# A change to a kernel

A Trainium2 kernel in raw Bass. Each change is traced through the code before it is run; then its result is given, and at the end why.

## The inputs

From the reference program:

~~~python
kernel_name = 'mk_vit_tower_d1_tok_img256_r4_731083'
~~~

The reference program's inputs, by name, type and shape:

~~~text
x: float32 [64, 1, 224, 224]
L0_tok_weight: float32 [1600, 64]
L0_tok_bias: float32 [64]
L0_attn_w_qkv: float32 [192, 64]
L0_attn_b_qkv: float32 [192]
L0_attn_w_proj: float32 [64, 64]
L0_attn_b_proj: float32 [64]
L0_attn_scale: float32 []
L0_attn_riem_scale: float32 []
L0_attn_grassman_scale: float32 []
L0_attn_bn_gamma: float32 [24]
L0_attn_bn_beta: float32 [24]
L0_attn_bn_mean: float32 [24]
L0_attn_bn_var: float32 [24]
L0_attn_conv_w: float32 [8, 24]
L0_attn_conv_b: float32 [8]
L0_ffn_router_w1: float32 [64, 32]
L0_ffn_router_b1: float32 [32]
L0_ffn_router_w2: float32 [32, 6]
L0_ffn_router_b2: float32 [6]
L0_ffn_expert_w1: float32 [6, 64, 64]
L0_ffn_expert_b1: float32 [6, 64]
L0_ffn_expert_w2: float32 [6, 64, 64]
L0_ffn_expert_b2: float32 [6, 64]
L0_ffn_expert_w3: float32 [6, 64, 64]
L0_ffn_expert_b3: float32 [6, 64]
~~~

## The kernel

This version passes the check below. Parts that the changes do not touch are left out, as marked.

~~~python
from contextlib import ExitStack
import concourse.bass as bass
from concourse import mybir
B, IMG = 64, 224
PH, PW, SH, SW = 64, 25, 64, 12
NH = (IMG - PH) // SH + 1
NW = (IMG - PW) // SW + 1
N = NH * NW
C, H = 64, 8
D = C // H
E, RH = 6, 32
EPS = 1e-5
PAIRS = B // 2
COLS = PAIRS * N
GROUPS = 4
GP = PAIRS // GROUPS
GN = GP * N
NC4 = 4
NI = 8
QB = (N + NI - 1) // NI
HI = H * NI
QM = (QB + 1) * NI
XW = SW * (NW - 1) + PW + 1
SP = GP // 2
SN = SP * N
STEPS = 2 * GROUPS
STRIPS = SP * NH
PER = NW + 2
PHASES = SW // 2
RAWS, ROWS = 4, 3
# ... lines 31 to 34 left out
TT = 2 * N
T2 = PAIRS // 2
BP = PAIRS // 2
BT = T2 // 2
# ... lines 39 to 44 stand in the diff
def _columns():
    at, where = 0, {}
    for name, n in [("tok", WO * C), ("vec", 32),
                    ("ident", 128), ("eye64", 64), ("center", 128), ("avg", 128), ("headmask", H), ("eye8", D * D),
                    ("wq", 128), ("wk", 128), ("wv_a", C), ("wv_b", C),
                    ("conv", 3 * HI), ("wproj", 128), ("wr1", 2 * RH), ("wr2", 2 * E), ("b3", 128), ("erow", EW),
                    ("w1", 3 * 128), ("w2", 3 * 128), ("w3", 3 * C)]:
# ... lines 52 to 59 left out
def vit_tower_kernel(nc, x, wpack, out):
# ... lines 61 to 66 left out
    with ExitStack() as ctx:
# ... lines 68 to 70 left out
        bank = [PS[:, 512 * i:512 * (i + 1)] for i in range(8)]
# ... lines 72 to 74 left out
        def w(name, rows=128):
            a, b = COL[name]
            return W[0:rows, a:b]
        def vec(name, rows=128, n=1):
            a = COL["vec"][0] + VEC[name]
            return W[0:rows, a:a + n]
        ident = w("ident")
        h_sb = sb("h", [128, COLS])
        q_sb = sb("q", [128, COLS + 8])
        k_sb = sb("k", [128, COLS])
        n_sb = sb("normed", [128, COLS])
        KBD = sb("kbd", [128, PAIRS * 2 * N])
        VBD = sb("vbd", [128, PAIRS * H // 2 * 2 * VW])
# ... lines 88 to 90 left out
        rstd = sb("rstd", [128, 2 * GN])
        convw = sb("convw", [2 * HI, 3 * HI])
        mixc = sb("mixc", [2 * HI, 16])
# ... lines 94 to 103 left out
        vbd = VBD[:, :].rearrange("p (c y g d) -> p c y g d", y=3, g=2, d=D)
# ... lines 105 to 109 left out
        at = [0]
        def part(b, n):
            a = at[0]
            at[0] += n
            assert at[0] <= (RAWS * XG, ROWS * 2 * RG + PAD)[b], at[0]
            return pixels_sb[b][:, a:a + n]
# ... lines 116 to 121 stand in the diff
        small = part(0, 256)
        linv = part(0, 4 * D * D)
        ik = part(0, 2 * D * D)
        iqk = part(0, 4 * D * D)
        zcols = part(0, D * BP)
        prods = part(0, D // 2 * 4 * D * D)
        mmat = part(0, 4 * D * D)
        bdm = part(0, BP * 128)
        at[0] = 0
# ... lines 131 to 134 left out
        at[0] = 0
# ... lines 136 to 139 left out
        rmaxc = [part(1, 8) for _ in range(2)]
        raw_heads = [part(1, 4 * N) for _ in range(2)]
        rh = part(1, GN)
        lg = part(1, GN)
        whl = part(1, T2 * 2 * EW)
        NR = 2 * E * BT
        rt = [part(1, NR) for _ in range(7)]
        r1 = [part(1, 2 * BT) for _ in range(4)]
# ... lines 148 to 156 stand in the diff
            rh_mm rh_done lg_mm lg_done lt_mm route route_exp wt_mm wt_done
            erows_done l1 h1a_done h1b_done l2 h2_done spread scaled third summed outt_done out_tr tiles_out stored
# ... lines 159 to 164 stand in the diff
            if u < 6:
                return bank[4]
            return bank[(4, 7)[q] if u < 9 else (4, 0, 1)[(2 * u + q) % 3]]
        def router_bank(b):
# ... lines 169 to 171 left out
        def slot(buf, g):
            return buf[:, (g % 2) * GN:(g % 2 + 1) * GN]
        def strips_in(queue, e, half):
            if e >= RAWS:
                queue.wait_ge(S[f"even{half}"], e - RAWS + 1)
                queue.wait_ge(S[f"odd{half}"], e - RAWS + 1)
            dst = raw(e, half).rearrange("p (a c) -> p a c", a=STRIPS)
            b0 = half * PAIRS + e * SP
            for i in range(NH):
                src = x[b0:b0 + SP, 0, i * SH:i * SH + PH, 0:XW].rearrange("b r c -> r b c")
                queue.dma_start(dst[:, i:STRIPS:NH, 0:XW], src).then_inc(S[f"pix{half}_{e}"], 16)
        def to_phases(eng, copy, e, half, par):
            eng.wait_ge(S[f"pix{half}_{e}"], 16 * NH)
            eng.wait_ge(S["raw_pads"], 1)
            if e >= ROWS:
                eng.wait_ge(S["embed"], e - ROWS + 1)
            src = raw(e, half).rearrange("p (a j u t) -> p t u a j", a=STRIPS, j=PER, u=PHASES)[:, par]
            copy(phases(e, half)[64 * par:64 * par + 64], src).then_inc(S[("even", "odd")[par] + str(half)], 1)
        @block.sync
        def _(sp):
            b = COL["vec"][1]
            sp.dma_start(W[:, 0:b], wpack[:, 0:b]).then_inc(S["w_embed"], 16)
            for e in range(STEPS):
                strips_in(sp, e, 0)
                if e == 2:
                    sp.dma_start(W[:, b:NCOLS], wpack[:, b:NCOLS]).then_inc(S["w_rest"], 16)
            for g in range(GROUPS):
                sp.wait_ge(S["tiles_out"], g + 1)
                tiles = osb[0:TT, g * 4 * 2 * C:(g + 1) * 4 * 2 * C].rearrange("p (t h c) -> p h t c", h=2, c=C)
                for half in range(2):
                    r0 = half * COLS + g * GN
                    sp.dma_start(outf[r0:r0 + GN, :].rearrange("(t p) c -> p t c", p=TT),
                                 tiles[:, half]).then_inc(S["stored"], 16)
            sp.wait_ge(S["stored"], 16 * 2 * GROUPS)
        @block.gpsimd
        def _(pool):
            pool.memset(pixels_sb[0][:, :].rearrange("p (a c) -> p a c", c=PER * SW)[:, :, XW:], 0.0).then_inc(S["raw_pads"], 1)
            pool.memset(wr2[:, :], 0.0).then_inc(S["zero_wr2"], 1)
            pool.memset(VBD[:, :], 0.0).then_inc(S["zero_vbd"], 1)
            for u in range(2):
                pool.memset(pr[u][:, :], 0.0).then_inc(S["pads"], 1)
            pool.memset(q_sb[:, COLS:COLS + 8], 0.0).then_inc(S["pads"], 1)
            pool.memset(ones[:, :], 0.0).then_inc(S["pads"], 1)
            pool.wait_ge(S["pads"], 4)
            for half in range(2):
                pool.memset(ones[64 * half:64 * half + N, :].rearrange("p (y g d) -> p y g d", y=3, g=2)[:, 0:3:2, half, :],
                            1.0).then_inc(S["pads"], 1)
            pool.wait_ge(S["pads"], 6)
# ... lines 220 to 236 stand in the diff
                for k, src in enumerate((q_sb, k_sb)):
                    pool.tensor_copy(atop.rearrange("p (n a k) -> p a n k", n=D, k=2)[:, :, :, k],
                                     src[:, b * 2 * GN:(b + 1) * 2 * GN].rearrange("p (a n) -> p a n", n=N)[:, :, 0:D])\
                        .then_inc(S["atop_cp"], 1)
                pool.wait_ge(S["atop_cp"], 2 * b + 2)
                for g in (2 * b, 2 * b + 1):
                    pool.tensor_copy(kbd[:, g * GP:(g + 1) * GP, 0, :],
                                     k_sb[:, gcols(g)].rearrange("p (a n) -> p a n", n=N)).then_inc(S["kbd_k"], 1)
            def block_queries(s, u, wait):
# ... lines 246 to 248 left out
                pool.tensor_tensor(qbd[u][:, :].rearrange("p (c h i) -> p c h i", c=QB, h=H),
                                   qv.unsqueeze(2).to_broadcast([128, QB, H, NI]),
                                   w("headmask").unsqueeze(1).unsqueeze(3).to_broadcast([128, QB, H, NI]),
                                   ALU.mult).then_inc(S["qbd_ready"], 1)
            def second_products():
# ... lines 254 to 259 left out
                for j in range(J):
                    pool.tensor_tensor(prods[:, j * 256:(j + 1) * 256].rearrange("p (h c a) -> p h c a", h=4, c=D),
                                       iqv[:, :, j, :].unsqueeze(3).to_broadcast([128, 4, D, D]),
                                       ikv[:, :, j, :].unsqueeze(2).to_broadcast([128, 4, D, D]),
                                       ALU.mult).then_inc(S["mstep"], 1)
                pool.wait_ge(S["mstep"], done + J)
                pool.tensor_tensor(prods[:, 0:512], prods[:, 0:512], prods[:, 512:1024], ALU.add).then_inc(S["mstep"], 1)
                pool.wait_ge(S["mstep"], done + 1 + J)
                pool.tensor_tensor(mmat.rearrange("p (c h a) -> p h c a", c=D, h=4),
                                   prods[:, 0:256].rearrange("p (h c a) -> p h c a", h=4, c=D),
                                   prods[:, 256:512].rearrange("p (h c a) -> p h c a", h=4, c=D),
                                   ALU.add).then_inc(S["mstep"], 1)
            def second_blocks():
# ... lines 273 to 276 left out
                for g in range(2):
                    for half in range(2):
                        r = slice(64 * half, 64 * half + 64)
                        dst = bdm[r, g * GP * 128:(g + 1) * GP * 128].rearrange("p (a c) -> p a c", c=128)
                        pool.tensor_tensor(dst[:, :, 64 * half:64 * half + 64].rearrange("p a (h c) -> p a h c", c=D),
# ... lines 282 to 288 stand in the diff
            for s in range(2):
                block_queries(s, s, False)
            for s in range(2, 10):
                block_queries(s, s % 2, True)
            for q in range(2):
                for place in range(2):
                    half = place if q == 0 else 1 - place
                    pool.tensor_copy(erows[:, :].rearrange("p (j q h c) -> p j q h c", j=3, q=2, h=2)[:, :, q, place, :],
                                     w("erow", 2 * EW).rearrange("p (h j q) -> p h j q", h=2, q=2)[:, half, :, q].unsqueeze(2)
                                     .to_broadcast([2 * EW, 3, C])).then_inc(S["erows_done"], 1)
# ... lines 299 to 310 left out
        def _(act):
            def squares_ln(g, first_bank, tag=""):
                act.wait_ge(S[f"cen{tag}_mm"], g + 1)
                if g >= 2:
                    act.wait_ge(S[f"var{tag}_mm"], g - 1)
                nc.scalar.activation(slot(sq, g), bank[first_bank + g % 2][:, 0:GN], ACT.Square).then_inc(S[f"sq{tag}_done"], 1)
            def std_ln(g, first_bank, tag=""):
                act.wait_ge(S[f"var{tag}_mm"], g + 1)
                if g >= 2:
                    act.wait_ge(S[f"xn{tag}_done"], g - 1)
                nc.scalar.activation(slot(rstd, g), bank[first_bank + g % 2][:, 0:GN], ACT.Ln,
                                     bias=vec("eps")).then_inc(S[f"ln{tag}_done"], 1)
                act.wait_ge(S[f"ln{tag}_done"], g + 1)
                nc.scalar.activation(slot(rstd, g), slot(rstd, g), ACT.Exp, scale=-0.5).then_inc(S[f"std{tag}_done"], 1)
            def logarithms():
                nc.scalar.preload_act_table_set("natural_log_exp_and_others")
            def fold_weights():
# ... lines 328 to 333 left out
                nc.scalar.activation(b2e[:, :], bank[5][:, 3 * C:3 * C + 6], ACT.Copy).then_inc(S["folded"], 1)
                nc.scalar.activation(br[:, :], bank[5][:, 3 * C + 6:3 * C + 8], ACT.Copy).then_inc(S["folded"], 1)
                act.wait_ge(S["zero_wr2"], 1)
                for r in range(2):
                    rows = slice(64 * r, 64 * r + 64)
                    nc.scalar.activation(wr2[rows, 64 * r:64 * r + 2 * E], bank[5][rows, 3 * C + 8:3 * C + 8 + 2 * E],
                                         ACT.Copy).then_inc(S["folded"], 1)
# ... lines 341 to 344 left out
            def gelu(g):
                act.wait_ge(S["embed"], 2 * g + 2)
                nc.scalar.activation(h_sb[:, gcols(g)], bank[g % 2][:, 0:GN], ACT.Gelu,
                                     bias=vec("tok_bias")).then_inc(S["gelu_done"], 1)
            def fold_projection():
                act.wait_ge(S["folded_mm"], 2)
                nc.scalar.activation(w("wproj"), bank[0][:, 0:128], ACT.Copy).then_inc(S["folded_wp"], 1)
                nc.scalar.activation(vec("bproj"), bank[0][:, 128:129], ACT.Identity, bias=vec("bproj")).then_inc(S["folded_wp"], 1)
            def q_and_k(g):
                act.wait_ge(S["q_mm"], g + 1)
                nc.scalar.activation(q_sb[:, gcols(g)], bank[6][:, 0:GN], ACT.Identity,
                                     bias=vec("bq")).then_inc(S["q_done"], 1)
                act.wait_ge(S["k_mm"], g + 1)
                nc.scalar.activation(k_sb[:, gcols(g)], bank[7][:, 0:GN], ACT.Identity,
                                     bias=vec("bk")).then_inc(S["k_done"], 1)
            def tokens(t):
                act.wait_ge(S["tok_tr"], t + 1)
# ... lines 362 to 372 stand in the diff
                nc.scalar.activation(small[:, 32:64], small[:, 0:32], ACT.Ln).then_inc(S["pivot_ln"], 1)
                act.wait_ge(S["pivot_ln"], b + 1)
                nc.scalar.activation(small[:, 32:64], small[:, 32:64], ACT.Exp, scale=-0.5).then_inc(S["roots_done"], 1)
            def grass_keys(b):
                for g in (2 * b, 2 * b + 1):
                    act.wait_ge(S["kp_mm"], g + 1)
                    nc.scalar.activation(kbd[:, g * GP:(g + 1) * GP, 1, :],
                                         bank[4 + 2 * b + g % 2][:, 0:GN].rearrange("p (a n) -> p a n", n=N),
                                         ACT.Copy).then_inc(S["kp_done"], 1)
# ... lines 382 to 384 left out
            nc.scalar.activation(mixc[0:HI, 0:3], vec("var_0", HI, 3), ACT.Sqrt, bias=vec("eps", HI)).then_inc(S["sqv"], 1)
# ... lines 386 to 395 left out
            squares_ln(0, 2)
            shift(4)
            gelu(1)
            logarithms()
            std_ln(0, 4)
            squares_ln(1, 2)
            shift(5)
            std_ln(1, 4)
# ... lines 404 to 436 stand in the diff
                act.wait_ge(S["dots"], s + 1)
                src = bank_pair(0, 128, 8 * N)
                e = er[u][:, 0:8 * N].rearrange("p (g c n) -> p g c n", g=2, n=N)
                r = er[u][:, 8 * N:24 * N].rearrange("p (g c) -> p g c", g=2)
                nc.scalar.activation(e, src.rearrange("p g (c k n) -> p g c k n", k=2, n=N)[:, :, :, 0, :],
                                     ACT.Copy).then_inc(S["sq3"], 1)
                nc.scalar.activation(r, src, ACT.Square).then_inc(S["sq3"], 1)
            def exponentials(s, u, wait):
# ... lines 445 to 447 left out
                dst = pr[u][:, :].rearrange("p (c g n) -> p (c g) n", g=2, n=64)[:, :, 0:N]
                nc.scalar.activation(dst, tb[u].rearrange("p (a n) -> p a n", n=N),
                                     ACT.Exp).then_inc(S["exp_s"], 1)
            def keys_out(s, u, wait):
# ... lines 452 to 454 left out
                nc.scalar.activation(pts[u][0:64 + N, :].rearrange("p (h r x i) -> p r x h i", h=H, r=2, i=NI),
                                     bank_pair(4, 64 + N, NC4 * HI).rearrange("p r (x h i) -> p r x h i", x=NC4, h=H),
                                     ACT.Copy).then_inc(S["pt_s"], 1)
# ... lines 458 to 584 left out
        def _(dve):
            count = {}
            def link(ins, name):
                count[name] = count.get(name, 0) + 1
                ins.then_inc(S[name], 1)
                dve.wait_ge(S[name], count[name])
            def shift(e):
                to_phases(dve, nc.vector.tensor_copy, e, 0, 0)
                to_phases(dve, nc.vector.tensor_copy, e, 0, 1)
# ... lines 594 to 600 stand in the diff
                    dve.wait_ge(S["cgram_done"], t - 1)
                nc.vector.tensor_tensor(gm, bank[6 + t % 2][:, 0:4 * C].rearrange("p (a h d) -> p a h d", a=4, d=D),
# ... lines 603 to 612 stand in the diff
            lrow = small[:, 68:96].rearrange("p (h i) -> p h i", h=4)
            u_ = small[:, 96:128].rearrange("p (h d) -> p h d", h=4)
            npv = small[:, 128:132]
# ... lines 616 to 627 stand in the diff
                dve.wait_ge(S["g_mm"], b + 1)
                nc.vector.tensor_copy(A[:, :, :, 0:D],
                                      bank[4 + 2 * b][:, 0:256].rearrange("p (n h d) -> p h d n", n=D, h=4)).then_inc(S["aug_done"], 1)
                dve.wait_ge(S["aug_done"], 3 * (b + 1))
            def eliminate(j):
                m = D - 1 - j
                link(nc.vector.reciprocal(rc, A[:, :, j, j]), "elim")
# ... lines 635 to 640 left out
                link(nc.vector.tensor_tensor(rows, rows, tmp, ALU.subtract), "elim")
            def qr_scale(b):
                diag = aug.rearrange("p (h r) -> p h r", h=4)[:, :, 0:D * 3 * D:3 * D + 1]
                piv = small[:, 0:32].rearrange("p (h d) -> p h d", h=4)
                nc.vector.tensor_copy(piv, diag).then_inc(S["pivots"], 1)
                dve.wait_ge(S["roots_done"], b + 1)
                rs = small[:, 32:64].rearrange("p (h d) -> p h d", h=4)
                both = A[:, :, :, D:3 * D]
                link(nc.vector.tensor_tensor(both, both, rs.unsqueeze(3).to_broadcast([128, 4, D, 2 * D]), ALU.mult), "elim")
            def signs(j):
                tjj = A[:, :, j, D + j]
                link(nc.vector.tensor_scalar(u_[:, :, j], tjj, 0.0, -2.0, ALU.is_ge, ALU.mult), "lu")
                if j == D - 1:
                    return
                m = D - 1 - j
                link(nc.vector.scalar_tensor_tensor(npv, u_[:, :, j], 1.0, tjj, ALU.add, ALU.subtract), "lu")
                link(nc.vector.reciprocal(nrc, npv), "lu")
                link(nc.vector.tensor_tensor(lc[:, :, 0:m], A[:, :, j, D + j + 1:2 * D],
                                             nrc.unsqueeze(2).to_broadcast([128, 4, m]), ALU.mult), "lu")
                tmp = etmp[:, 0:4 * m * m].rearrange("p (h k i) -> p h k i", h=4, k=m)
                link(nc.vector.tensor_tensor(tmp, A[:, :, j + 1:D, D + j].unsqueeze(3).to_broadcast([128, 4, m, m]),
                                             lc[:, :, 0:m].unsqueeze(2).to_broadcast([128, 4, m, m]), ALU.mult), "lu")
                tr = A[:, :, j + 1:D, D + j + 1:2 * D]
                link(nc.vector.tensor_tensor(tr, tr, tmp, ALU.add), "lu")
            def signed_inverse(b):
                link(nc.vector.tensor_scalar(sg, small[:, 96:128], 1.0, None, ALU.add), "lu")
# ... lines 667 to 689 left out
            def block_m(b):
                dve.wait_ge(S["z_mm"], b + 1)
                dve.wait_ge(S["zero_bdm"], 1)
                z = bank[5 + 2 * b][:, 0:D * BP].rearrange("p (c a) -> p a c", c=D)
                for g in range(2):
                    for half in range(2):
                        r = slice(64 * half, 64 * half + 64)
                        dst = bdm[r, g * GP * 128:(g + 1) * GP * 128].rearrange("p (a c) -> p a c", c=128)
                        nc.vector.tensor_tensor(dst[:, :, 64 * half:64 * half + 64].rearrange("p a (h c) -> p a h c", c=D),
                                                z[r, g * GP:(g + 1) * GP, :].unsqueeze(2).to_broadcast([64, GP, H, D]),
                                                w("headmask")[r].unsqueeze(1).unsqueeze(3).to_broadcast([64, GP, H, D]),
                                                ALU.mult).then_inc(S["bd_done"], 1)
# ... lines 702 to 709 left out
            dve.wait_ge(S["w_rest"], 16)
            link(nc.vector.reciprocal(mixc[0:HI, 3:6], mixc[0:HI, 0:3]), "prep")
            link(nc.vector.tensor_tensor(mixc[0:HI, 6:9], mixc[0:HI, 3:6], vec("gamma_0", HI, 3), ALU.mult), "prep")
            link(nc.vector.tensor_tensor(mixc[0:HI, 9:12], mixc[0:HI, 6:9], vec("scale_0", HI, 3), ALU.mult), "prep")
            link(nc.vector.tensor_tensor(mixc[0:HI, 12:15], mixc[0:HI, 6:9], vec("mean_0", HI, 3), ALU.mult), "prep")
            link(nc.vector.tensor_tensor(mixc[0:HI, 0:3], vec("beta_0", HI, 3), mixc[0:HI, 12:15], ALU.subtract), "prep")
# ... lines 716 to 757 stand in the diff
                if wait:
                    dve.wait_ge(S["exp_s"], s - 1)
                a = bank_pair(2, 128, 4 * N).rearrange("p r (a n) -> p r a n", n=N)
                nc.vector.reduce_max(rmax[u].rearrange("p (r a) -> p r a", r=2), a, AX).then_inc(S["rmax_s"], 1)
                dve.wait_ge(S["rmax_s"], s + 1)
                nc.vector.tensor_scalar(rmaxc[u], rmax[u], cvec, None, ALU.add).then_inc(S["rmaxc_s"], 1)
                dve.wait_ge(S["rmaxc_s"], s + 1)
                nc.vector.scalar_tensor_tensor(tb[u].rearrange("p (r a n) -> p r a n", r=2, n=N), a, cvec,
                                               rmaxc[u].rearrange("p (r a) -> p r a", r=2).unsqueeze(3)
                                               .to_broadcast([128, 2, 4, N]),
                                               ALU.add, ALU.subtract).then_inc(S["sub_s"], 1)
# ... lines 769 to 772 left out
            def normalise(t):
                dve.wait_ge(S["rsum_s"], t + 1)
                v = raw_heads[t % 2].rearrange("p (a k n) -> p a k n", a=2, k=2)
                nc.vector.tensor_tensor(n_sb[:, ds(2 * t * N, 2 * N)].rearrange("p (a n) -> p a n", a=2), v[:, :, 0, :], v[:, :, 1, :],
                                        ALU.mult).then_inc(S["o_done"], 2)
# ... lines 778 to 831 left out
            def route_parts(b):
                dst = whl[0:TT, b * BT * 2 * EW:(b + 1) * BT * 2 * EW].rearrange("p (t k e) -> p t k e", k=2, e=EW)
# ... lines 834 to 841 left out
            def first_out(u):
# ... lines 843 to 845 left out
                nc.vector.tensor_scalar(h1[u % 2][1], bank[1][:, 0:GN], vec(f"b1_{u % 3}"), 0.0, ALU.add, ALU.max).then_inc(S["h1b_done"], 1)
            def scale(u, q):
# ... lines 848 to 850 left out
                nc.vector.tensor_tensor(a, a, spread_bank(u, q)[:, 0:GN], ALU.mult).then_inc(S["scaled"], 1)
            def add_residual(g):
# ... lines 853 to 855 left out
                nc.vector.tensor_tensor(outt[g % 2], bank[5][:, 0:GN], k_sb[:, gcols(g)], ALU.add).then_inc(S["summed"], 1)
                dve.wait_ge(S["summed"], g + 1)
                nc.vector.tensor_tensor(outt[g % 2], outt[g % 2], bank[6][:, 0:GN], ALU.add).then_inc(S["outt_done"], 1)
            def factorise(i):
                if i < D - 1:
                    eliminate(i)
                elif i == D - 1:
                    qr_scale(1)
                elif i < 2 * D:
                    signs(i - D)
# ... lines 866 to 871 stand in the diff
            at_step = {1: ((), (2,)), 2: ((3,), (4,)), 3: ((5,), (6,)), 4: ((), (7,)), 5: ((8,), ()), 6: ((9,), (10,)), 7: ((11,), (12,)),
                       8: ((13,), (14,)), 9: ((15,), (16,))}
            for s in range(1, 14):
# ... lines 875 to 948 left out
        def _(pe):
            def embed(e):
# ... lines 951 to 956 left out
                if g == 3:
                    pe.wait_ge(S["qk_tok_done"], BT)
                for v in range(WO):
                    for half in range(2):
                        j = v // PHASES
                        src = phases(e, half)[:, v % PHASES, :, j:j + NW]
# ... lines 963 to 965 left out
            def fold_projection():
                pe.wait_ge(S["turned"], 1)
                nc.tensor.matmul(bank[0][:, 0:128], turned[:, :], w("wproj"), start=True, stop=True).then_inc(S["folded_mm"], 1)
                nc.tensor.matmul(bank[0][:, 128:129], w("wproj"), vec("bv"), start=True, stop=True).then_inc(S["folded_mm"], 1)
# ... lines 970 to 975 left out
            def variance(g, first_bank, tag=""):
                pe.wait_ge(S[f"sq{tag}_done"], g + 1)
                if g >= 2:
                    pe.wait_ge(S[f"ln{tag}_done"], g - 1)
                nc.tensor.matmul(bank[first_bank + g % 2][:, 0:GN], w("avg"), slot(sq, g),
                                 start=True, stop=True).then_inc(S[f"var{tag}_mm"], 1)
            def q_and_k(g):
                pe.wait_ge(S["xn_done"], g + 1)
                pe.wait_ge(S["folded"], 8)
# ... lines 985 to 991 stand in the diff
                nc.tensor.matmul(bank[7][:, 0:GN], w("wk"), n_sb[:, gcols(g)], start=True, stop=True).then_inc(S["k_mm"], 1)
            def tokens(t):
                if t >= 2:
                    pe.wait_ge(S["qk_tok_done"], t - 1)
                for a in range(2):
                    c = slice((2 * t + a) * N, (2 * t + a + 1) * N)
# ... lines 998 to 1054 stand in the diff
                li = linv.rearrange("p (h r) -> p h r", h=4)
                for k in range(2):
                    for jh in range(2):
                        last = nc.tensor.matmul(bank[4 + 2 * b][64 * jh:64 * jh + 64, k * 128:(k + 1) * 128], ident[:, k:128:2],
                                                li[:, :, jh * 32:(jh + 1) * 32], start=True, stop=True)
                last.then_inc(S["sel_mm"], 1)
            def m_to_columns(b):
                pe.wait_ge(S["mstep"], (D // 2 + 2) * (b + 1))
                for c in range(D):
                    for i in range(4):
                        last = nc.tensor.matmul(bank[5 + 2 * b][32 * i:32 * i + 32, c * BP:(c + 1) * BP], mmat[:, c * 32:(c + 1) * 32],
                                                w("eye64")[:, BP * i:BP * (i + 1)], start=True, stop=True)
                last.then_inc(S["z_mm"], 1)
            def grass_keys(b):
                for g in (2 * b, 2 * b + 1):
                    pe.wait_ge(S["bd_done"], 4 * b + 2 * (g % 2) + 2)
                    if g % 2 == 1:
                        pe.wait_ge(S["bd_done"], 4 * b + 4)
                    for a in range(GP):
                        p = g * GP + a
                        i = (g % 2) * GP + a
                        for half in range(2):
                            last = nc.tensor.matmul(bank[4 + 2 * b + g % 2][64 * half:64 * half + 64, a * N:(a + 1) * N],
                                                    bdm[:, i * 128 + 64 * half:i * 128 + 64 * half + 64],
                                                    k_sb[:, p * N:(p + 1) * N], start=True, stop=True)
                    last.then_inc(S["kp_mm"], 1)
# ... lines 1081 to 1086 left out
            pe.wait_ge(S["w_rest"], 16)
# ... lines 1088 to 1091 left out
            for half in range(2):
# ... lines 1093 to 1097 left out
                for n, (at, src) in enumerate(((3 * C + 6, vec("br1", 64)), (3 * C + 7, vec("br2", 64)), (3 * C + 8, w("wr2", 64)))):
                    last = nc.tensor.matmul(bank[5][r, at:at + (2 * E if n == 2 else 1)], ident[0:64, 0:64], src, start=True, stop=True)
            last.then_inc(S["fold_mm"], 1)
            center(0, 2, "gelu_done", h_sb)
            embed(3)
            variance(0, 4)
            center(1, 2, "gelu_done", h_sb)
            embed(4)
# ... lines 1106 to 1146 stand in the diff
                return min(x, QB - 1)
            def all_dots(s, u, wait):
                pe.wait_ge(S["qbd_ready"], s + 1)
                if wait:
# ... lines 1151 to 1160 left out
            def mixing(s, u, wait):
# ... lines 1162 to 1166 left out
                for k in range(3):
                    src = e if k == 0 else d[:, k - 1]
# ... lines 1169 to 1186 left out
            def values(s, u, wait):
                pe.wait_ge(S["pt_s"], s + 1)
                if wait:
                    pe.wait_ge(S["raw_s"], s)
                for k in range(2):
                    at = 256 + k * N
                    for x in range(2):
                        for c in range(H // 2):
                            h = 2 * c + x
                            if k == 0:
                                lhs = VBD[0:64 + N, ds(s * (H * VW) + c * 2 * VW + x * 2 * D, 4 * D)]
                            else:
                                lhs = ones[0:64 + N, x * 2 * D:(x + 2) * 2 * D]
                            last = nc.tensor.matmul(bank[5][32 * c:32 * c + 32, at:at + N], lhs,
                                                    pts[u][0:64 + N, h * QM:h * QM + N], start=(x == 0), stop=(x == 1))
                last.then_inc(S["av_s"], 1)
# ... lines 1203 to 1289 left out
            def spread(u, q):
# ... lines 1291 to 1308 left out
                nc.tensor.matmul(spread_bank(u, q)[:, 0:GN], erows[:, a:a + 2 * C], slot(wt, g), start=True, stop=True).then_inc(S["spread"], 1)
# ... lines 1310 to 1329 left out
            def output_tiles(g):
                pe.wait_ge(S["outt_done"], g + 1)
                if g == 2:
                    pe.wait_ge(S["scaled"], 18)
                for t in range(4):
# ... lines 1335 to 1341 stand in the diff
            step(10, 0, True)
            select_q_and_k(1)
            step(11, 1, True)
            step(12, 0, True)
            m_to_columns(1)
# ... lines 1347 to 1465 left out
        for src, n in (("gamma", "gamma"), ("beta", "beta"), ("mean", "mean"), ("var", "var")):
# ... lines 1467 to 1473 left out
    for half in range(2):
# ... lines 1475 to 1485 left out
        for part in range(2):
# ... lines 1487 to 1517 left out
~~~

## The check

Each version is built for the chip and then run in the instruction-level simulator with its race detector on. The run must end, and the outputs must be finite and agree with the reference within bounds. A version can fail by a data race, a semaphore race, a deadlock, NaN or inf, wrong values, a read of memory that it has not written, or a refusal by the build. The simulator fills memory that was never written with NaN and refuses most reads of bytes that still belong to an earlier tile.

## Change 1, to the kernel above

~~~diff
--- before.py
+++ after.py
@@ -39,6 +39,7 @@
 EW = 2 * E
 UNITS = 3 * GROUPS
 VW = 3 * D
+TOKEN_SLOTS = RAWS + 3
 ROUTE_LOGITS = 5
 ROUTE_TOP = ROUTE_LOGITS + 3 + 3 * (E - 1) + 2
 ROUTE_ALL = ROUTE_TOP + 9
@@ -116,6 +117,7 @@
         qk_tok = [part(0, 4 * 128) for _ in range(2)]
         gmask = [part(0, 4 * C) for _ in range(2)]
         cgram = part(0, D * 32)
+        grams = part(0, BT * 4 * C)
         atop = part(0, D * 32)
         aug = part(0, 4 * D * 3 * D)
         etmp = part(0, 4 * D * 2 * D)
@@ -148,9 +150,9 @@
         S = {n: ctx.enter_context(nc.semaphore(n)) for n in """
             w_embed w_rest pix0_0 pix1_0 pix0_1 pix1_1 pix0_2 pix1_2 pix0_3 pix1_3 pix0_4 pix1_4 pix0_5 pix1_5 pix0_6 pix1_6 pix0_7 pix1_7 even0 odd0 even1 odd1 raw_pads embed gelu_done prep sqv
             fold_mm folded sq_done cen_mm var_mm ln_done std_done xn_done
-            zero_wr2 zero_vbd zero_tok zero_bdm pads
+            zero_wr2 zero_vbd zero_bdm pads
             q_mm k_mm q_done k_done kbd_k tok_tr v_mm qk_tok_done v_tok_done
-            gram_mm gmask_done cgram_done atop_cp atop_mm g_mm aug_done elim pivots pivot_ln roots_done lu linv_done sel_mm
+            gram_mm gmask_done cgram_done gram_cp atop_cp atop_mm g_mm aug_done elim pivots pivot_ln roots_done lu linv_done sel_mm
             mstep z_mm ik_cp sel_cp z_cp bd_done kp_mm kp_done cvec_mm cvec
             qbd_ready dots sq3 mix rmax_s rmaxc_s sub_s exp_s tr_s pt_s av_s raw_s rsum_s o_done turned folded_mm folded_wp
             proj_mm h_attn sq2_done cen2_mm var2_mm ln2_done std2_done xn2_done
@@ -159,6 +161,10 @@
             """.split()}
         block = ctx.enter_context(nc.Block())
         outf = out[:, :, :].rearrange("b n c -> (b n) c")
+        def tokens_free(eng):
+            for half in range(2):
+                eng.wait_ge(S[f"even{half}"], TOKEN_SLOTS)
+                eng.wait_ge(S[f"odd{half}"], TOKEN_SLOTS)
         def gcols(g):
             return slice(g * GN, (g + 1) * GN)
         def spread_bank(u, q):
@@ -220,17 +226,10 @@
             for e in range(STEPS):
                 to_phases(pool, pool.tensor_copy, e, 1, 1)
             pool.wait_ge(S["odd1"], STEPS)
-            for half in range(2):
-                pool.wait_ge(S[f"even{half}"], STEPS)
-                pool.wait_ge(S[f"odd{half}"], STEPS)
-            for u in range(2):
-                pool.memset(qk_tok[u], 0.0).then_inc(S["zero_tok"], 1)
-            pool.memset(bdm, 0.0).then_inc(S["zero_bdm"], 1)
             def keys(b):
                 for g in (2 * b, 2 * b + 1):
                     pool.wait_ge(S["k_done"], g + 1)
                 pool.wait_ge(S["q_done"], 2 * b + 2)
-                pool.wait_ge(S["zero_bdm"], 1)
                 if b == 1:
                     pool.wait_ge(S["kbd_k"], 2)
                     pool.wait_ge(S["atop_mm"], 1)
@@ -282,7 +281,24 @@
                                            z[r, g * GP:(g + 1) * GP, :].unsqueeze(2).to_broadcast([64, GP, H, D]),
                                            w("headmask")[r].unsqueeze(1).unsqueeze(3).to_broadcast([64, GP, H, D]),
                                            ALU.mult).then_inc(S["bd_done"], 1)
+            def scale_ln(g):
+                pool.wait_ge(S["std_done"], g + 1)
+                pool.tensor_tensor(n_sb[:, gcols(g)], h_sb[:, gcols(g)], slot(rstd, g), ALU.mult).then_inc(S["xn_done"], 1)
+            tokens_free(pool)
             keys(0)
+            pool.wait_ge(S["prep"], 5)
+            pool.wait_ge(S["kbd_k"], 2)
+            for k in range(3):
+                for r in range(2):
+                    pool.tensor_scalar(convw[r * HI:(r + 1) * HI, k * HI:(k + 1) * HI], w("conv", HI)[:, k * HI:(k + 1) * HI],
+                                       mixc[0:HI, 9 + k:10 + k], None, ALU.mult).then_inc(S["prep"], 1)
+                    pool.wait_ge(S["prep"], 6 + 2 * k + r)
+            for half in range(2):
+                pool.wait_ge(S[f"even{half}"], STEPS)
+                pool.wait_ge(S[f"odd{half}"], STEPS)
+            pool.memset(bdm, 0.0).then_inc(S["zero_bdm"], 1)
+            scale_ln(2)
+            scale_ln(3)
             keys(1)
             pool.wait_ge(S["kbd_k"], GROUPS)
             pool.wait_ge(S["w_rest"], 16)
@@ -362,11 +378,18 @@
                 if t >= 2:
                     act.wait_ge(S["gram_mm"], t - 1)
                 nc.scalar.activation(qk_tok[t % 2][0:N, :], bank[t % 2][0:N, :], ACT.Copy).then_inc(S["qk_tok_done"], 1)
-                act.wait_ge(S["v_mm"], t + 1)
+            def gram_copy(t):
+                act.wait_ge(S["gram_mm"], t + 1)
+                c = 4 * (t % BT)
+                nc.scalar.activation(grams.rearrange("p (m a) -> p a m", a=4 * BT)[:, c:c + 4, :],
+                                     bank[6 + t % 2][:, 0:4 * C].rearrange("p (a m) -> p a m", a=4),
+                                     ACT.Copy).then_inc(S["gram_cp"], 1)
+            def values(g):
+                act.wait_ge(S["v_mm"], g + 1)
                 for half in range(2):
                     r = slice(64 * half, 64 * half + N)
-                    nc.scalar.activation(vbd[r, 2 * t * H // 2:(2 * t + 2) * H // 2, 0:3:2, half, :],
-                                         bank[2 + t % 2][r, 0:2 * C].rearrange("p (c x d) -> p c x d", x=2, d=D),
+                    nc.scalar.activation(vbd[r, g * GP * H // 2:(g + 1) * GP * H // 2, 0:3:2, half, :],
+                                         bank[2 + g % 2][r, 0:GP * C].rearrange("p (c x d) -> p c x d", x=2, d=D),
                                          ACT.Copy).then_inc(S["v_tok_done"], 1)
             def pivot_roots(b):
                 act.wait_ge(S["pivots"], b + 1)
@@ -404,33 +427,40 @@
             q_and_k(0)
             shift(6)
             gelu(2)
+            q_and_k(1)
+            tokens_free(act)
+            for t in range(BT):
+                tokens(t)
+            squares_ln(2, 2)
             shift(7)
-            squares_ln(2, 2)
-            q_and_k(1)
             act.wait_ge(S["zero_vbd"], 1)
+            values(0)
+            logarithms()
+            std_ln(2, 4)
+            values(1)
             nc.scalar.activation(turned[:, :].rearrange("p (h g d) -> p h g d", h=H, g=2),
                                  ident.rearrange("p (g h d) -> p h g d", g=2, h=H), ACT.Copy).then_inc(S["turned"], 1)
-            act.wait_ge(S["zero_tok"], 2)
-            for t in range(BT):
-                tokens(t)
-                if t == 1:
-                    logarithms()
-                    std_ln(2, 4)
             pivot_roots(0)
-            fold_projection()
             gelu(3)
             q_and_k(2)
+            fold_projection()
             squares_ln(3, 2)
+            tokens(BT)
             logarithms()
-            tokens(BT)
+            std_ln(3, 4)
             tokens(BT + 1)
-            std_ln(3, 4)
-            for t in range(BT + 2, T2):
+            gram_copy(BT)
+            for t in range(BT + 2, BT + 4):
                 tokens(t)
-                if t == BT + 3:
-                    q_and_k(3)
-                if t == BT + 7:
-                    grass_keys(0)
+                gram_copy(t - 1)
+            values(2)
+            q_and_k(3)
+            for t in range(BT + 4, T2):
+                tokens(t)
+                gram_copy(t - 1)
+            gram_copy(T2 - 1)
+            values(3)
+            grass_keys(0)
             def squares(s, u, wait):
                 if wait:
                     act.wait_ge(S["mix"], s - 1)
@@ -594,7 +624,7 @@
             def scale_ln(g, src, dst, tag=""):
                 dve.wait_ge(S[f"std{tag}_done"], g + 1)
                 nc.vector.tensor_tensor(dst[:, gcols(g)], src[:, gcols(g)], slot(rstd, g), ALU.mult).then_inc(S[f"xn{tag}_done"], 1)
-            def gram_blocks(t):
+            def gram_block(t):
                 dve.wait_ge(S["gram_mm"], t + 1)
                 gm = gmask[t % 2][:, :].rearrange("p (a h d) -> p a h d", a=4, h=H)
                 if t >= 2:
@@ -603,10 +633,7 @@
                                         w("headmask").unsqueeze(1).unsqueeze(3).to_broadcast([128, 4, H, D]),
                                         ALU.mult).then_inc(S["gmask_done"], 1)
                 dve.wait_ge(S["gmask_done"], t + 1)
-                if t == BT:
-                    dve.wait_ge(S["g_mm"], 1)
-                c = 4 * (t % BT)
-                nc.vector.tensor_reduce(cgram.rearrange("p (d a) -> p a d", d=D)[:, c:c + 4, :],
+                nc.vector.tensor_reduce(cgram.rearrange("p (d a) -> p a d", d=D)[:, 4 * t:4 * t + 4, :],
                                         gm.rearrange("p a h d -> p a d h"), AX, ALU.add).then_inc(S["cgram_done"], 1)
             A = aug.rearrange("p (h d c) -> p h d c", h=4, d=D)
             rc = small[:, 64:68]
@@ -616,12 +643,11 @@
             nrc = small[:, 132:136]
             lc = small[:, 136:164].rearrange("p (h i) -> p h i", h=4)
             sg = small[:, 164:196]
-            def qr_load(b):
-                if b == 0:
-                    dve.wait_ge(S["w_rest"], 16)
+            def qr_eye():
                 nc.vector.tensor_copy(A[:, :, :, 2 * D:3 * D],
                                       w("eye8").rearrange("p (d c) -> p d c", d=D).unsqueeze(1)
                                       .to_broadcast([128, 4, D, D])).then_inc(S["aug_done"], 1)
+            def qr_load(b):
                 dve.wait_ge(S["atop_mm"], b + 1)
                 nc.vector.tensor_copy(A[:, :, :, D:2 * D],
                                       bank[5 + 2 * b][:, 0:256].rearrange("p (n h d) -> p h d n", n=D, h=4)).then_inc(S["aug_done"], 1)
@@ -716,42 +742,22 @@
             scale_ln(1, h_sb, n_sb)
             shift(6)
             shift(7)
-            for k in range(3):
-                cw = w("conv", HI)[:, k * HI:(k + 1) * HI]
-                for r in range(2):
-                    link(nc.vector.tensor_scalar(convw[r * HI:(r + 1) * HI, k * HI:(k + 1) * HI], cw, mixc[0:HI, 9 + k:10 + k],
-                                                 None, ALU.mult), "prep")
+            dve.wait_ge(S["cvec_mm"], 1)
+            link(nc.vector.tensor_tensor(mixc[0:HI, 15:16], bank[5][0:HI, 508:509], vec("conv_b", HI), ALU.add), "cvec")
+            link(nc.vector.tensor_copy(mixc[HI:2 * HI, 15:16], mixc[0:HI, 15:16]), "cvec")
+            tokens_free(dve)
+            qr_eye()
             for t in range(BT):
-                gram_blocks(t)
-                if t == 0:
-                    scale_ln(2, h_sb, n_sb)
+                gram_block(t)
             qr_load(0)
             for j in range(D - 1):
                 eliminate(j)
             qr_scale(0)
-            signs(0)
-            signs(1)
-            gram_blocks(BT)
-            signs(2)
-            signs(3)
-            scale_ln(3, h_sb, n_sb)
-            gram_blocks(BT + 1)
-            signs(4)
-            gram_blocks(BT + 2)
-            signs(5)
-            signs(6)
-            signs(7)
-            dve.wait_ge(S["cvec_mm"], 1)
-            link(nc.vector.tensor_tensor(mixc[0:HI, 15:16], bank[4][0:HI, 508:509], vec("conv_b", HI), ALU.add), "cvec")
-            link(nc.vector.tensor_copy(mixc[HI:2 * HI, 15:16], mixc[0:HI, 15:16]), "cvec")
+            for j in range(D):
+                signs(j)
             signed_inverse(0)
-            gram_blocks(BT + 3)
             q_times_k(0)
-            gram_blocks(BT + 4)
-            gram_blocks(BT + 5)
             block_m(0)
-            gram_blocks(BT + 6)
-            gram_blocks(BT + 7)
             cvec = mixc[:, 15:16]
             def row_max(s, u, wait):
                 dve.wait_ge(S["mix"], s + 1)
@@ -866,6 +872,7 @@
                 else:
                     signed_inverse(1)
             step(0, 0)
+            qr_eye()
             qr_load(1)
             factorise(0)
             factorise(1)
@@ -985,7 +992,9 @@
                 if g >= 1:
                     pe.wait_ge(S["q_done"], g)
                 if g >= 2:
-                    pe.wait_ge(S["gmask_done"], BT if g == 2 else BT + 3)
+                    pe.wait_ge(S["gmask_done"], BT)
+                if g == 3:
+                    pe.wait_ge(S["gram_cp"], 3)
                 nc.tensor.matmul(bank[6][:, 0:GN], w("wq"), n_sb[:, gcols(g)], start=True, stop=True).then_inc(S["q_mm"], 1)
                 if g >= 1:
                     pe.wait_ge(S["k_done"], g)
@@ -998,57 +1007,50 @@
                     for k, src in enumerate((q_sb, k_sb)):
                         last = nc.tensor.transpose(bank[t % 2][0:N, (2 * a + k) * 128:(2 * a + k + 1) * 128], src[:, c], ident)
                 last.then_inc(S["tok_tr"], 1)
-                if t >= 2:
-                    pe.wait_ge(S["v_tok_done"], 2 * (t - 1))
-                for a in range(2):
-                    c = slice((2 * t + a) * N, (2 * t + a + 1) * N)
+            def values(g):
+                for a in range(GP):
+                    c = slice((g * GP + a) * N, (g * GP + a + 1) * N)
                     for half in range(2):
-                        last = nc.tensor.matmul(bank[2 + t % 2][64 * half:64 * half + N, a * C:(a + 1) * C],
+                        last = nc.tensor.matmul(bank[2 + g % 2][64 * half:64 * half + N, a * C:(a + 1) * C],
                                                 n_sb[:, c], w("wv_a" if half == 0 else "wv_b"), start=True, stop=True)
                 last.then_inc(S["v_mm"], 1)
             def gram(t):
                 pe.wait_ge(S["qk_tok_done"], t + 1)
-                if t >= 2:
+                if t >= BT + 2:
+                    pe.wait_ge(S["gram_cp"], t - BT - 1)
+                elif 2 <= t < BT:
                     pe.wait_ge(S["gmask_done"], t - 1)
                 for a in range(4):
                     for half in range(2):
-                        blk = qk_tok[t % 2][:, a * 128 + 64 * half:a * 128 + 64 * half + 64]
+                        blk = qk_tok[t % 2][0:N, a * 128 + 64 * half:a * 128 + 64 * half + 64]
                         last = nc.tensor.matmul(bank[6 + t % 2][64 * half:64 * half + 64, a * C:(a + 1) * C], blk, blk,
                                                 start=True, stop=True)
                 last.then_inc(S["gram_mm"], 1)
-            def first_tokens(b, t):
-                if t == b * BT:
-                    pe.wait_ge(S["q_done"], 2 * b + 1)
-                    pe.wait_ge(S["k_done"], 2 * b + 1)
-                    pe.wait_ge(S["gelu_done"], 3 + b)
-                pe.wait_ge(S["sq_done"], 3 + (b if t > b * BT else 0))
-                tokens(t)
-            def tokens_and_grams(b, between={}):
-                for t in range(b * BT + 2, (b + 1) * BT):
-                    if t == b * BT + BT // 2:
-                        pe.wait_ge(S["q_done"], 2 * b + 2)
-                        pe.wait_ge(S["k_done"], 2 * b + 2)
-                    tokens(t)
-                    gram(t - 1)
-                    if t in between:
-                        between[t](0)
-                    elif t == BT + 3:
-                        q_and_k(3)
-                gram((b + 1) * BT - 1)
-            def to_rows(dst, src):
+            def atop_rows(b):
+                pe.wait_ge(S["atop_cp"], 2 * b + 2)
                 for n in range(D):
                     for r0 in range(0, 128, 32):
-                        last = nc.tensor.matmul(dst[r0:r0 + 32, n * 32:(n + 1) * 32], src[:, n * 32:(n + 1) * 32],
+                        last = nc.tensor.matmul(bank[5 + 2 * b][r0:r0 + 32, n * 32:(n + 1) * 32], atop[:, n * 32:(n + 1) * 32],
                                                 ident[:, r0:r0 + 32], start=True, stop=True)
-                return last
-            def qr_operands(b):
-                pe.wait_ge(S["atop_cp"], 2 * b + 2)
-                pe.wait_ge(S["ln_done"], 3 + b)
-                if b == 1:
-                    pe.wait_ge(S["gmask_done"], T2)
-                to_rows(bank[5 + 2 * b], atop).then_inc(S["atop_mm"], 1)
-                pe.wait_ge(S["cgram_done"], (b + 1) * BT)
-                to_rows(bank[4 + 2 * b], cgram).then_inc(S["g_mm"], 1)
+                last.then_inc(S["atop_mm"], 1)
+            def gram_rows(b):
+                if b == 0:
+                    pe.wait_ge(S["cgram_done"], BT)
+                    for n in range(D):
+                        for r0 in range(0, 128, 32):
+                            last = nc.tensor.matmul(bank[4][r0:r0 + 32, n * 32:(n + 1) * 32], cgram[:, n * 32:(n + 1) * 32],
+                                                    ident[:, r0:r0 + 32], start=True, stop=True)
+                else:
+                    pe.wait_ge(S["gram_cp"], BT)
+                    blocks = grams.rearrange("p (h n a) -> p h n a", h=H, n=D)
+                    for n in range(D):
+                        for h in range(4):
+                            for i in range(4):
+                                r0 = 32 * i
+                                last = nc.tensor.matmul(bank[6][r0:r0 + 32, n * 32 + h * D:n * 32 + (h + 1) * D],
+                                                        blocks[:, 4 * (i % 2) + h, n, :], ident[:, r0 + h * D:r0 + (h + 1) * D],
+                                                        start=True, stop=True)
+                last.then_inc(S["g_mm"], 1)
             def select_q_and_k(b):
                 pe.wait_ge(S["linv_done"], b + 1)
                 pe.wait_ge(S["cvec"], 2)
@@ -1106,41 +1108,69 @@
             variance(1, 4)
             q_and_k(0)
             embed(5)
+            q_and_k(1)
+            pe.wait_ge(S["prep"], 5)
+            pe.wait_ge(S["ln_done"], 2)
+            for k in range(3):
+                last = nc.tensor.matmul(bank[5][0:HI, 508:509], w("conv", HI)[:, k * HI:(k + 1) * HI], mixc[0:HI, k:k + 1],
+                                        start=(k == 0), stop=(k == 2))
+            last.then_inc(S["cvec_mm"], 1)
             center(2, 2, "gelu_done", h_sb)
-            q_and_k(1)
-            variance(2, 4)
-            first_tokens(0, 0)
-            first_tokens(0, 1)
             pe.wait_ge(S["q_done"], 2)
             pe.wait_ge(S["k_done"], 2)
-            gram(0)
-            tokens_and_grams(0)
-            qr_operands(0)
-            pe.wait_ge(S["qk_tok_done"], BT)
-            fold_projection()
+            pe.wait_ge(S["gelu_done"], 3)
+            tokens(0)
+            for t in range(1, BT):
+                tokens(t)
+                gram(t - 1)
+            gram(BT - 1)
+            pe.wait_ge(S["cvec"], 1)
+            atop_rows(0)
+            gram_rows(0)
+            pe.wait_ge(S["sq_done"], 3)
+            values(0)
+            pe.wait_ge(S["aug_done"], 3)
+            variance(2, 4)
+            values(1)
             embed(6)
             embed(7)
             q_and_k(2)
-            pe.wait_ge(S["v_tok_done"], 2 * BT)
+            pe.wait_ge(S["qk_tok_done"], BT)
+            fold_projection()
+            pe.wait_ge(S["v_tok_done"], 4)
             center(3, 2, "gelu_done", h_sb)
-            pe.wait_ge(S["folded_wp"], 2)
-            first_tokens(1, BT)
-            first_tokens(1, BT + 1)
-            pe.wait_ge(S["aug_done"], 3)
-            variance(3, 4)
             pe.wait_ge(S["q_done"], 3)
             pe.wait_ge(S["k_done"], 3)
-            gram(BT)
+            pe.wait_ge(S["gelu_done"], 4)
+            pe.wait_ge(S["folded_wp"], 2)
+            tokens(BT)
+            variance(3, 4)
+            for t in range(BT + 1, BT + 4):
+                tokens(t)
+                gram(t - 1)
+            values(2)
+            q_and_k(3)
+            pe.wait_ge(S["sq_done"], 4)
+            values(3)
+            pe.wait_ge(S["q_done"], 4)
+            pe.wait_ge(S["k_done"], 4)
+            tokens(BT + 4)
+            gram(BT + 3)
+            pe.wait_ge(S["ln_done"], 4)
+            select_q_and_k(0)
+            tokens(BT + 5)
+            gram(BT + 4)
+            tokens(BT + 6)
+            gram(BT + 5)
+            tokens(BT + 7)
+            gram(BT + 6)
+            m_to_columns(0)
+            gram(BT + 7)
+            grass_keys(0)
             pe.wait_ge(S["prep"], 11)
-            pe.wait_ge(S["ln_done"], 4)
-            for k in range(3):
-                last = nc.tensor.matmul(bank[4][0:HI, 508:509], w("conv", HI)[:, k * HI:(k + 1) * HI], mixc[0:HI, k:k + 1],
-                                        start=(k == 0), stop=(k == 2))
-            last.then_inc(S["cvec_mm"], 1)
-            tokens_and_grams(1, {BT + 4: select_q_and_k, BT + 6: m_to_columns, BT + 7: grass_keys})
             pe.wait_ge(S["kp_done"], 2)
             pe.wait_ge(S["kbd_k"], GROUPS)
-            pe.wait_ge(S["v_tok_done"], 2 * T2)
+            pe.wait_ge(S["v_tok_done"], 2 * GROUPS)
             pe.wait_ge(S["qk_tok_done"], T2)
             def block_at(c, r):
                 x = 4 * (c // 2 if r == 0 else 1 - c // 2) + 2 * r + c % 2
@@ -1335,7 +1365,9 @@
                     last = nc.tensor.transpose(tiles_bank(g)[0:TT, t * 2 * C:(t + 1) * 2 * C], outt[g % 2][:, t * TT:(t + 1) * TT], ident)
                 last.then_inc(S["out_tr"], 1)
             step(0, 0)
-            qr_operands(1)
+            pe.wait_ge(S["gram_cp"], BT)
+            atop_rows(1)
+            gram_rows(1)
             for s in range(1, 6):
                 step(s, s % 2)
             steady(step, 6, 10)
~~~

### Trace

1. The diff, hunk by hunk.
- `TOKEN_SLOTS = RAWS + 3` is 7.
- `grams` adds `BT * 4 * C` columns to the overlay of `pixels_sb[0]`.
- `zero_tok` goes and `gram_cp` comes.
- `tokens_free` waits for 7 on the four even/odd semaphores.
- GpSimd: the `qk_tok` memsets go, the `bdm` memset moves after `keys(0)`, and `convw` and `scale_ln(2)`, `scale_ln(3)` arrive.
- ScalarE: `values(g)` per group, `gram_copy`, a new order.
- VectorE: `gram_block` for `t < BT` only, `qr_eye`, and `cvec` early in bank 5.
- TensorE: `values`, `gram` over `0:N`, `atop_rows`, `gram_rows`, a new order.

2. Overlay sizes. NH = 3, NW = 17, N = 51, GP = 8, SP = 4, STRIPS = 12, PER = 19, so one raw slot is 12·19·12 = 2736 columns if a slot holds exactly the strips, as the `raw` views imply. BT = 8. Running ends: `qk_tok` 1024, `gmask` 1536, `cgram` 1792, `grams` 3840, `atop` 4096, `aug` 4864, `etmp` 5376, `small` 5632, `linv` 5888, `ik` 6016, `iqk` 6272, `zcols` 6400, `prods` 7424, `mmat` 7680, `bdm` 9728. The assert limit is 10944.

3. Is 7 enough? Slots 0 to 2 end at 8208 and are last filled by steps 4, 5, 6. Seven increments on each semaphore mean these were read out. Everything through `mmat` ends below 8208. Of these parts only `bdm` enters slot 3, and its memset follows GpSimd's waits for `STEPS` on all four. VectorE's `block_m` waits `zero_bdm`. The three writing engines call `tokens_free` before their first write. Overlay parts at lines 131-139 are left out.

4. Unzeroed `qk_tok`. Rows N and up were zeroed before. `gram` now reads `qk_tok[t % 2][0:N, ...]`, exactly the rows that ScalarE's `[0:N, :]` copy writes, so no unwritten row is contracted.

5. Layout of `grams`. The copy puts bank column a·64+m at m·32 + 4(t%8) + a, and 8 tokens fill all 32 values of a. `gram_rows(1)` views m as (h n). For i, h, its output at partition 32i+a, column n·32+h·8+d, is channel 32i+8h+d with head `4 * (i % 2) + h`. The masked reduction of block 0 picks the same head for that channel. All 128 partitions of `grams` are written, so the identity's zeros meet finite numbers.

6. First grams on TensorE. Banks 6 and 7 are released by `q_done` 2 and `k_done` 2. Banks 0 and 1 are released by `gelu_done` 3. `gram(2)` waits `gmask_done` 1; `gram(7)` waits 6. `tokens(7)` waits `qk_tok_done` 6. Each of these is supplied by an instruction not behind TensorE's next one.

7. Later grams. `gram(8)` and `gram(9)` carry no bank wait of their own, but `q_done` 3 and `k_done` 3 stand before `tokens(BT)`, and `q_and_k(2)` waited `gmask_done` 8. `gram(10)` waits `gram_cp` 1, `gram(15)` waits 6; copy t-2 has number t-9, which matches. `q_and_k(3)` waits `gram_cp` 3, covering grams 8, 9 and 10. `gram(11)` follows `k_done` 4.

8. Could ScalarE and TensorE block each other there? ScalarE runs tokens 8, `std_ln(3)`, tokens 9, copy 8, tokens 10, copy 9, tokens 11, copy 10, `values(2)`, `q_and_k(3)`. TensorE issues tokens 8, variance 3, tokens 9, gram 8, tokens 10, gram 9, tokens 11, gram 10, values 2. `gram(10)` needs `qk_tok_done` 11 and copy 8; both come before ScalarE waits for gram 10. The tail pairs the same way, and `values(3)` on ScalarE waits for an earlier issue.

9. Banks 2 and 3. `values(0)` follows `sq_done` 3, so centers 1 and 2 were read. `center(3)` follows `v_tok_done` 4, two copies for each of two groups. `values(2)` overwrites bank 2 after the same 4; `values(3)` takes bank 3 after `sq_done` 4. A group is 8·64 = 512 fp32, one whole bank. The final wait is 2·4 = 8.

10. Banks 4 and 5. The `cvec` column goes to bank 5 after `ln_done` 2; `atop_rows(0)` waits `cvec` 1, so VectorE has read it. `gram_rows(0)` fills bank 4, and `variance(2, 4)` waits `aug_done` 3: one from `qr_eye`, two from `qr_load(0)`. `variance(3, 4)` comes later in the queue. `select_q_and_k(0)` waits `ln_done` 4, which covers `m_to_columns(0)` in bank 5 too.

11. Bank 0 with the folded projection: it follows `qk_tok_done` 8, and `tokens(BT)` follows `folded_wp` 2. `embed(6)` into bank 1 has the kept `qk_tok_done` wait.

12. `prep` now has two writers. VectorE makes 5, and GpSimd waits for 5 before adding 6 to 11. Can TensorE's `prep` 5 be met by a GpSimd increment? The GpSimd wait excludes it. `convw` is used after `prep` 11.

13. GpSimd operands of `convw`: SBUF only, fp32 [64,1] scalar. Inputs start at partition 0 and for r = 1 the output starts at 64. The Trainium skill does not state an equal-start rule for GpSimd, so a refusal has no printed support, though it stays a residual risk. Each of these ops is waited for, so no core order is assumed.

14. `xn_done` likewise has two writers. GpSimd's `scale_ln(2)` stands after `k_done` 2 in `keys(0)`, which needs `xn_done` 2 from VectorE. Thus counts 3 and 4 are GpSimd's. `std_done` 3 and 4 cover the `rstd` slots; the `xn_done` wait in `std_ln(3)` itself is for 2.

15. Longer cycle: GpSimd waits for `STEPS` before `scale_ln(2)`; that needs ScalarE's `shift(7)`, behind tokens 0-7 and `squares_ln(2)`. These need VectorE's `gram_block`s and TensorE's grams, which need only `odd1` 7 and `cvec_mm`. `keys(0)` needs `q_and_k(1)`, which precedes `tokens(0)`. ScalarE's `pivot_roots(0)` depends on VectorE's elimination, fed by `gram_rows(0)`, issued before `embed(6)`. No cycle closes.

16. Second factorisation. After `step(0, 0)` TensorE waits `gram_cp` 8, so banks 6 and 7 are read and `grams` is full. `atop_rows(1)` waits `atop_cp` 4. `qr_eye` plus `qr_load(1)` bring `aug_done` to 6, as waited.

17. Weighing. The riskiest access is the early reuse of raw slots by `grams` and `aug`; `eng.wait_ge(S[f"even{half}"], TOKEN_SLOTS)` and its partner close it, with `mmat` ending at 7680 below 8208. No printed line gives a fault; the left-out overlays and the shifted GpSimd output remain as risks. The forecast is a pass.

Verdict before the run: it passes the check (chance of passing: 80 in 100).

### Result

The version passed the check. It also gave the right result on a Trainium2 chip.

## Why change 1 passed

A near version failed with a data race:

~~~text
RaceCondition: Serialization hazard (Pool instruction with Q7 core 4 writing SBUF partitions 64-79 then Pool instruction with Q7 core 0 writing SBUF partitions 64-79): the earlier instruction is Pool instruction #25 and engine Pool is only synchronized with Pool instructions through #23 when the current instruction issues; two Q7 cores both reading, or both writing, the same 16 SBUF partitions at the same time can corrupt data and hang the Pool engine (seen on trn2 hardware). Make the Pool engine wait for the earlier instruction's completion before it issues the current one.
Earlier instruction:
[cut]
~~~

From that version to this one:

~~~diff
--- before.py
+++ after.py
@@ -288,8 +288,10 @@
             keys(0)
             pool.wait_ge(S["prep"], 5)
+            pool.wait_ge(S["kbd_k"], 2)
             for k in range(3):
                 for r in range(2):
                     pool.tensor_scalar(convw[r * HI:(r + 1) * HI, k * HI:(k + 1) * HI], w("conv", HI)[:, k * HI:(k + 1) * HI],
                                        mixc[0:HI, 9 + k:10 + k], None, ALU.mult).then_inc(S["prep"], 1)
+                    pool.wait_ge(S["prep"], 6 + 2 * k + r)
             for half in range(2):
                 pool.wait_ge(S[f"even{half}"], STEPS)
~~~

The most delicate spot is GpSimd's new `convw` loop. Its `r = 0` operation writes partitions 0-63. Its `r = 1` operation writes `convw[r * HI:(r + 1) * HI, ...]`, partitions 64-127, and since Pool's Q7 cores are counted from the operand's start partition, core 0 writes 64-79 there. The copies into `kbd` in `keys(0)` span all 128 partitions from 0, so there core 4 writes 64-79.

The Trainium skill's GPSIMD page says consecutive Pool instructions are no barrier between cores. The message states the deciding rule: two cores both writing the same 16 partitions need a wait for the earlier instruction's completion. It does not depend on the buffers being the same.

The near version lacked `pool.wait_ge(S["kbd_k"], 2)`. The last wait printed there on Pool's own completions was on `atop_cp`, before the `kbd` copies; the wait for `prep` 5 counts VectorE's operations. Its message names core 4, then core 0, both writing 64-79. The pair is likely the second `kbd` copy and the first `r = 1` `convw` operation.

The other added line, `pool.wait_ge(S["prep"], 6 + 2 * k + r)`, likewise orders the last `convw` operation (core 0 on 64-79) before `pool.memset(bdm, 0.0)` (core 4 there). Removing only that line was not run.

The trace in hindsight. The deciding place is step 13, which closed it only in part: "Each of these ops is waited for" rests on the `prep` waits, but the trace never named `pool.wait_ge(S["kbd_k"], 2)`, nor that core 0 and core 4 meet on 64-79. Step 17 put the greatest risk in the raw slots instead.

Step 15 is false in "need only `odd1` 7 and `cvec_mm`": `tokens_free(dve)` asks for 7 on all four even/odd semaphores, and the grams also wait on ScalarE's copies. The cycle still does not close.

The counts recheck: 7680 below 8208, `bdm` to 9728 of 10944, `prep` 11, `aug_done` 3 and 6. Step 2 assumed the slot size and step 3 left the other overlays open; the pass settles those for the simulator, as it does step 13's shifted output. The chip result was right too.

To carry over. When operations on part of the partitions move to GpSimd, count the Q7 cores from each operand's start partition.
